# A change to a kernel

A Trainium2 kernel in Tile for eight cores. Each change is traced through the code before it is run; then its result is given, and at the end why.

## The inputs

From the reference program:

~~~python
kernel_name = 'mk_conv_preact_d1_conv_nchw768_a461b6'
_drawn_inputs = setup_float32
def setup_float32(seed: int = 0):
    np.random.seed(seed)
    _w = jnp.asarray
    def _rec_inputs():
        import jax
        import jax.numpy as jnp
        _gk = jax.random.key(0)
        x = -0.0001538 + 1 * jax.random.normal(jax.random.fold_in(_gk, 1), (8, 768, 32, 32), jnp.float32)
        return x
    x = _rec_inputs()
    def _L0_conv_setup():
        import jax, jax.numpy as jnp
        import numpy as np
        HEADS = 12
        key = jax.random.key(0)
        ks = jax.random.split(key, 5)
        B, C, H, W = (8, 768, 32, 32)
        s = 1.0 / np.sqrt(C)
        x = jax.random.normal(ks[0], (B, C, H, W), dtype=jnp.float32)
        Wq = jax.random.normal(ks[1], (C, C), dtype=jnp.float32) * s
        Wk = jax.random.normal(ks[2], (C, C), dtype=jnp.float32) * s
        Wv = jax.random.normal(ks[3], (C, C), dtype=jnp.float32) * s
        Wp = jax.random.normal(ks[4], (C, C), dtype=jnp.float32) * s
        return {'x': x, 'Wq': Wq, 'Wk': Wk, 'Wv': Wv, 'Wp': Wp}
    _L0_conv_all = _L0_conv_setup()
    _L0_conv_in = {k: v for k, v in _L0_conv_all.items() if k in ('Wq', 'Wk', 'Wv', 'Wp', )}
    del _L0_conv_all
    return {
        "x": x,
        "L0_conv_Wq": _L0_conv_in["Wq"],
        "L0_conv_Wk": _L0_conv_in["Wk"],
        "L0_conv_Wv": _L0_conv_in["Wv"],
        "L0_conv_Wp": _L0_conv_in["Wp"],
    }
def setup_float32(seed=0):
    import zlib
    import numpy as np
    out = dict(_drawn_inputs(seed))
    spreads = {}
    factors = {}
    for name, (base, spread) in spreads.items():
        noise = np.random.default_rng([zlib.crc32(name.encode()), seed]).standard_normal(out[name].shape)
        drawn = base * np.exp(spread * noise) if base else spread * noise
        out[name] = jnp.asarray(drawn.astype(out[name].dtype))
    for name, factor in factors.items():
        out[name] = (out[name] * factor).astype(out[name].dtype)
    return out
def setup_inputs():
    return {k: jnp.asarray(v).astype(jnp.bfloat16) for k, v in setup_float32(0).items()}
~~~

## The kernel

This version passes the check below.

~~~python
from contextlib import ExitStack
import ml_dtypes
import numpy as np
import concourse.bass as bass
import concourse.tile as tile
from concourse import bass_isa, mybir
from concourse.kernels.custom_comms.operand import get_peer_info
from concourse.libnrt import PhysicalAddress
from concourse.replica_groups import logical_to_physical_core_id
BF = mybir.dt.bfloat16
F32 = mybir.dt.float32
I32 = mybir.dt.int32
AF = mybir.ActivationFunctionType
ALU = mybir.AluOpType
AX = mybir.AxisListType
ENG = mybir.EngineType
CHUNKS = [(0, 512), (512, 256), (768, 256)]
SAFE = 1120.0
def input_shard_spec():
    return {"x": (("core_a", "core_b", "hbm"), None, None, None)}
def kernel(tc, ins, outs):
    nc = tc.nc
    xd = ins["x"].rearrange("o (p j) h w -> p (o j) (h w)", j=6)
    outd = outs[0].rearrange("b (p j) h w -> p b j (h w)", j=6)
    wd = {k: ins["L0_conv_W" + k] for k in "qkvp"}
    ident_d = nc.inline_tensor(np.eye(128).astype(ml_dtypes.bfloat16), name="ident_c")
    grp = np.kron(np.eye(32), np.full((4, 4), 1.0 / 24)).astype(np.float32)
    grp_d = nc.inline_tensor(grp, name="grp_c")
    es = ExitStack()
    pers = es.enter_context(tc.sbuf_pool(name="pers", bufs=1))
    psS = es.enter_context(tc.psum_pool(name="psS", bufs=2))
    psV = es.enter_context(tc.psum_pool(name="psV", bufs=1))
    psM = es.enter_context(tc.psum_pool(name="psM", bufs=2))
    ptp = es.enter_context(tc.sbuf_pool(name="ptp", bufs=6))
    atp = es.enter_context(tc.sbuf_pool(name="atp", bufs=7))
    smp = es.enter_context(tc.sbuf_pool(name="smp", bufs=2))
    sqp = es.enter_context(tc.sbuf_pool(name="sqp", bufs=6))
    xsp = es.enter_context(tc.sbuf_pool(name="xsp", bufs=1))
    early = ExitStack()
    ep = early.enter_context(tc.sbuf_pool(name="early", bufs=1))
    x = pers.tile([128, 6, 1024], BF, name="x")
    ident = pers.tile([128, 128], BF, name="ident")
    Gm = pers.tile([128, 128], F32, name="G")
    kT = pers.tile([128, 6, 1024], BF, name="kT")
    qT = pers.tile([128, 6, 1024], BF, name="qT")
    V = pers.tile([128, 8, 12, 65], BF, name="V")
    aT = pers.tile([128, 6, 1024], BF, name="aT")
    WpT = pers.tile([128, 6, 768], BF, name="WpT")
    xn = pers.tile([128, 6, 1024], BF, name="xn")
    WT = {"q": pers.tile([128, 6, 768], BF, name="WTq")}
    for k in "kv":
        WT[k] = ep.tile([128, 6, 768], BF, name="WT" + k)
    Wn = {k: ep.tile([128, 24, 192], BF, name="Wn" + k) for k in "kqvp"}
    ok = pers.tile([128, 3, 6], F32, name="ok")
    okc = pers.tile([128, 3], F32, name="okc")
    flag = {c: pers.tile([128, 1], I32, name="flag%d" % c) for c in (0, 1)}
    kn = pers.tile([128, 6], F32, name="kn")
    def load_w(k, c0, c1):
        for P in range(4):
            if k == "p":
                src = wd[k].rearrange("(C k) (ci P i) -> P k C ci i", k=32, P=4, i=32)[P]
                for ci in range(6):
                    nc.sync.dma_start(out=Wn[k][32 * P : 32 * P + 32, c0:c1, 32 * ci : 32 * ci + 32], in_=src[:, c0:c1, ci, :])
            else:
                src = wd[k].rearrange("(C k) (P e) -> P k C e", k=32, P=4)[P]
                nc.sync.dma_start(out=Wn[k][32 * P : 32 * P + 32, c0:c1, :], in_=src[:, c0:c1, :])
    PEW = [("k", 0), ("q", 0), ("v", 0), ("v", 1), ("v", 2)]
    Wf = {u: ep.tile([128, 768], BF, name="Wf%s%d" % u) for u in PEW}
    nc.sync.dma_start(out=ident[:], in_=ident_d[:, :])
    for j in range(6):
        nc.sync.dma_start(out=x[:, j, :], in_=xd[:, j, :])
    for k, t in PEW[:2]:
        nc.sync.dma_start(out=Wf[(k, t)][:], in_=wd[k][128 * t : 128 * t + 128, :])
    nc.sync.dma_start(out=Gm[:], in_=grp_d[:, :])
    for k, t in PEW[2:]:
        nc.sync.dma_start(out=Wf[(k, t)][:], in_=wd[k][128 * t : 128 * t + 128, :])
    load_w("k", 4, 12)
    load_w("q", 4, 12)
    load_w("k", 12, 24)
    load_w("q", 12, 24)
    load_w("v", 12, 24)
    load_w("p", 0, 24)
    epst = pers.tile([128, 1], F32, name="epst")
    nc.gpsimd.memset(epst[:], 1e-5)
    warm = pers.tile([128, 1], F32, name="warm")
    nc.scalar.activation(warm[:], epst[:], AF.Sqrt)
    sel = {"k": pers.tile([128, 2], BF, name="selk"), "q": pers.tile([128, 2], BF, name="selq")}
    for k, val in (("k", 1.0), ("q", 64.0)):
        nc.gpsimd.memset(sel[k][:], 0.0)
        for h in range(2):
            nc.gpsimd.memset(sel[k][64 * h : 64 * h + 64, h : h + 1], val)
    nc.gpsimd.memset(V[:, :, :, 64:65], 1.0)
    nc.gpsimd.memset(aT[:], 0.0)
    done = {("k", 0), ("q", 0), ("v", 0), ("v", 1), ("v", 2)}
    def wt_unit(k, t):
        def go():
            if k == "p":
                src = Wn[k][:, 4 * t : 4 * t + 4, :].rearrange("p C (j i) -> p j C i", j=6)
                dst = WpT
            else:
                src = Wn[k][:, 4 * t : 4 * t + 4, :].rearrange("p C (i j) -> p j C i", j=6)
                dst = WT[k]
            for j in range(6):
                nc.vector.transpose(dst[:, j, 128 * t : 128 * t + 128], src[:, j])
            done.add((k, t))
        return go
    ms = tc.manual_schedule(engines={ENG.PE, ENG.Activation, ENG.DVE})
    ms.__enter__()
    DT, AT = (0, 2, 4, 5), (1, 3)
    st = pers.tile([128, 8, 6], F32, name="st")
    sa = pers.tile([128, 4], F32, name="sa")
    junk = ep.tile([128, 1024], BF, name="junk")
    for i, j in enumerate(DT):
        for h in range(2):
            nc.vector.bn_stats(st[:, 2 * i + h, :], x[:, j, 512 * h : 512 * h + 512])
    for i, j in enumerate(AT):
        nc.scalar.activation(junk[:], x[:, j, :], AF.Copy, accum_out=sa[:, i : i + 1])
        nc.scalar.activation(junk[:], x[:, j, :], AF.Square, accum_out=sa[:, 2 + i : 3 + i])
    wu = psV.tile([128, 512], F32, name="pv1")
    def warm_pe(n):
        for _ in range(n):
            nc.tensor.matmul(wu[:], ident[:], x[:, 0, 0:512], start=True, stop=True)
    def pe_wt(u, pool, name):
        k, t = u
        pm = pool.tile([128, 6, 128], BF, name=name)
        for j in range(6):
            nc.tensor.transpose(pm[:, j, :], Wf[u][:, j:768:6], ident[:])
        return WT[k][:, :, 128 * t : 128 * t + 128], pm[:]
    warm_pe(10)
    for u in PEW[:2]:
        d, s = pe_wt(u, psM, "mt")
        nc.scalar.activation(d, s, AF.Copy)
    vw = [pe_wt(PEW[2], psS, "S"), pe_wt(PEW[3], psS, "S")]
    nc.scalar.activation(*vw[0], AF.Copy)
    sb = pers.tile([128, 2], F32, name="sb")
    nc.vector.tensor_reduce(sb[:], sa[:].rearrange("p (s i) -> p s i", i=2), axis=AX.X, op=ALU.add)
    nc.vector.tensor_scalar(sb[:], sb[:], 1.0 / 1024, None, op0=ALU.mult)
    mv = pers.tile([128, 2], F32, name="mv")
    nc.vector.bn_aggr(mv[:], st[:])
    m2 = pers.tile([128, 2], F32, name="m2")
    nc.vector.scalar_tensor_tensor(mv[:, 1:2], mv[:, 0:1], mv[:, 0:1], mv[:, 1:2], op0=ALU.mult, op1=ALU.add)
    nc.vector.scalar_tensor_tensor(m2[:], mv[:], 4.0, sb[:], op0=ALU.mult, op1=ALU.add)
    gps = psV.tile([128, 2], F32, name="pv0")
    nc.tensor.matmul(gps[:], Gm[:], m2[:], start=True, stop=True)
    warm_pe(4)
    gs = pers.tile([128, 2], F32, name="gs")
    nc.vector.tensor_copy(gs[:], gps[:])
    nvar = pers.tile([128, 1], F32, name="nvar")
    nc.vector.scalar_tensor_tensor(nvar[:], gs[:, 0:1], gs[:, 0:1], gs[:, 1:2], op0=ALU.mult, op1=ALU.subtract)
    sd = pers.tile([128, 1], F32, name="sd")
    nc.scalar.activation(sd[:], nvar[:], AF.Sqrt, bias=epst[:], scale=-1.0)
    rstd = pers.tile([128, 1], F32, name="rstd")
    nc.vector.reciprocal(rstd[:], sd[:])
    nmr = pers.tile([128, 1], F32, name="nmr")
    nc.vector.scalar_tensor_tensor(nmr[:], gs[:, 0:1], -1.0, rstd[:], op0=ALU.mult, op1=ALU.mult)
    XO = (0, 1, 2, 3, 4, 5)
    for h in range(2):
        cs = slice(512 * h, 512 * h + 512)
        for j in XO:
            if j in (2, 5):
                nc.scalar.activation(xn[:, j, cs], x[:, j, cs], AF.Identity, bias=nmr[:], scale=rstd[:])
            else:
                nc.vector.tensor_scalar(xn[:, j, cs], x[:, j, cs], gs[:, 0:1], rstd[:], op0=ALU.subtract, op1=ALU.mult)
    nc.scalar.activation(*vw[1], AF.Copy)
    nc.scalar.activation(warm[:], epst[:], AF.Exp)
    def evac_k(pair, n0, w, pm):
        nc.vector.tensor_copy(kT[:, pair, n0 : n0 + w], pm)
    def evac_q(pair, n0, w, pm):
        nc.scalar.activation(qT[:, pair, n0 : n0 + w], pm, AF.Copy, scale=0.125)
    def qk_unit(k, pair, n0, w):
        def go():
            pm = psM.tile([128, w], F32, name="mt")
            for j in range(6):
                nc.tensor.matmul(pm[:], WT[k][:, j, pair * 128 : pair * 128 + 128], xn[:, j, n0 : n0 + w], start=j == 0, stop=j == 5)
            (evac_k if k == "k" else evac_q)(pair, n0, w, pm[:])
            sq_unit(k, pair, n0, w)
        return go
    def v_unit(half, mt):
        def go():
            pm = psM.tile([128, 6, 64], F32, name="mt")
            for j in range(6):
                nc.tensor.matmul(pm[:], xn[:, j, mt * 128 : mt * 128 + 128], WT["v"][:, j, half * 384 : half * 384 + 384], start=j == 0, stop=j == 5)
            nc.scalar.activation(V[:, mt, half * 6 : half * 6 + 6, 0:64], pm[:], AF.Copy)
        return go
    sqs = {}
    def sq_unit(k, pair, n0, w):
        t = sqp.tile([128, w], BF, name="sq")
        src = (kT if k == "k" else qT)[:, pair, n0 : n0 + w]
        nc.vector.tensor_tensor(t[:], src, src, op=ALU.mult)
        sqs[(k, pair, n0)] = t
    def norm_unit(pair):
        def go():
            pm = psM.tile([128, 24], F32, name="mt")
            for i, (k, n0) in enumerate((("k", 0), ("k", 512), ("q", 0))):
                for b in range(4):
                    o = 8 * i + 2 * b
                    nc.tensor.matmul(pm[:, o : o + 2], sqs[(k, pair, n0)][:, 128 * b : 128 * b + 128], sel[k][:], start=True, stop=True)
            m = smp.tile([128, 2], F32, name="nm")
            nc.vector.tensor_reduce(m[:, 0:1], pm[:, 0:16], axis=AX.X, op=ALU.max)
            nc.vector.tensor_reduce(m[:, 1:2], pm[:, 16:24], axis=AX.X, op=ALU.max)
            a = smp.tile([128, 2], F32, name="na")
            nc.gpsimd.partition_all_reduce(a[:], m[:], 128, bass_isa.ReduceOp.max)
            nas[(0, pair)] = a
        return go
    nas = {}
    def norm_cmp(pair):
        a = nas.pop((0, pair))
        nc.vector.tensor_scalar(ok[:, 0, pair : pair + 1], a[:, 0:1], a[:, 1:2], SAFE, op0=ALU.add, op1=ALU.is_le)
        nc.vector.tensor_copy(kn[:, pair : pair + 1], a[:, 0:1])
    def norm_hi_unit(pair):
        def go():
            pm = psM.tile([128, 2, 4], F32, name="mt")
            for b in range(4):
                nc.tensor.matmul(pm[:, b // 2, 2 * (b % 2) : 2 * (b % 2) + 2], sqs[("q", pair, 512 + 256 * (b // 2))][:, 128 * (b % 2) : 128 * (b % 2) + 128], sel["q"][:], start=True, stop=True)
            m = smp.tile([128, 2], F32, name="nm")
            nc.vector.tensor_reduce(m[:], pm[:], axis=AX.X, op=ALU.max)
            a = smp.tile([128, 2], F32, name="na")
            nc.gpsimd.partition_all_reduce(a[:], m[:], 128, bass_isa.ReduceOp.max)
            nas[(1, pair)] = a
        return go
    def norm_hi_cmp(pair):
        a = nas.pop((1, pair))
        nc.vector.tensor_scalar(ok[:, 1:3, pair], a[:], kn[:, pair : pair + 1], SAFE, op0=ALU.add, op1=ALU.is_le)
    def exact(n0, w):
        with tc.For_i(0, 6, 1) as pi:
            ks = xsp.tile([128, 1024], BF, name="xk")
            nc.vector.tensor_copy(ks[:], kT[:, bass.ds(pi, 1), :])
            with tc.For_i(0, w, 128) as nn:
                qs = xsp.tile([128, 128], BF, name="xq")
                nc.vector.tensor_copy(qs[:], qT[:, bass.ds(pi, 1), bass.ds(nn + n0, 128)])
                at = xsp.tile([128, 128], BF, name="xat")
                for h in range(2):
                    r = slice(64 * h, 64 * h + 64)
                    sp = [psM.tile([128, 512], F32, name="mt") for _ in range(2)]
                    mx = xsp.tile([128, 2], F32, name="mx")
                    z = xsp.tile([128, 2], F32, name="z")
                    for i in range(2):
                        nc.tensor.matmul(sp[i][:], qs[r, :], ks[r, 512 * i : 512 * i + 512], start=True, stop=True)
                        nc.vector.tensor_reduce(mx[:, i : i + 1], sp[i][:], axis=AX.X, op=ALU.max)
                    nm = xsp.tile([128, 1], F32, name="xnm")
                    nc.vector.tensor_scalar(nm[:], mx[:, 0:1], mx[:, 1:2], -1.0, op0=ALU.max, op1=ALU.mult)
                    p = xsp.tile([128, 2, 512], BF, name="xp")
                    for i in range(2):
                        nc.scalar.activation(p[:, i, :], sp[i][:], AF.Exp, bias=nm[:], accum_out=z[:, i : i + 1])
                    tp = psM.tile([128, 8, 128], BF, name="mt")
                    for mt in range(8):
                        nc.tensor.transpose(tp[:, mt, :], p[:, mt // 4, 128 * (mt % 4) : 128 * (mt % 4) + 128], ident[:])
                    pt = xsp.tile([128, 8, 128], BF, name="xpt")
                    nc.vector.tensor_copy(pt[:], tp[:])
                    o = psM.tile([128, 64], F32, name="mt")
                    for mt in range(8):
                        nc.tensor.matmul(o[:], pt[:, mt, :], V[:, mt, bass.ds(2 * pi + h, 1), 0:64], start=mt == 0, stop=mt == 7)
                    rz = xsp.tile([128, 1], F32, name="xrz")
                    nc.vector.tensor_tensor(rz[:], z[:, 0:1], z[:, 1:2], op=ALU.add)
                    nc.vector.reciprocal(rz[:], rz[:])
                    nc.vector.tensor_scalar(at[:, r], o[:], rz[:], None, op0=ALU.mult)
                tq = psM.tile([128, 128], BF, name="mt")
                nc.tensor.transpose(tq[:], at[:], ident[:])
                nc.vector.tensor_copy(aT[:, bass.ds(pi, 1), bass.ds(nn + n0, 128)], tq[:])
    gate = {}
    def guard_flag(g, cs):
        a, b = cs[0], cs[-1] + 1
        nc.vector.tensor_reduce(okc[:, a : a + 1], ok[:, a:b, :], axis=AX.XY, op=ALU.min)
        for c in cs[1:]:
            nc.vector.tensor_copy(okc[:, c : c + 1], okc[:, a : a + 1])
        nc.vector.tensor_copy(flag[g][:], okc[:, a : a + 1])
    def guard_load(g):
        gate[g] = nc.values_load(flag[g][0:1, 0:1], min_val=0, max_val=1)
    def guard(g, cs):
        with tc.If(gate[g] == 0, preferred_fallthrough_block=False):
            exact(CHUNKS[cs[0]][0], sum(CHUNKS[c][1] for c in cs))
    macros = []
    for c, (n0, w) in enumerate(CHUNKS):
        nbs = w // 128
        for pair in range(6):
            blocks = [(mt, nb) for mt in range(8) for nb in range(nbs)]
            slots = [blocks[i : i + 4] for i in range(0, len(blocks), 4)]
            for i in range(0, len(slots), 2):
                macros.append((c, pair, slots[i : i + 2], i == 0, i + 2 >= len(slots)))
    NM = len(macros)
    first, last, fmt = {}, {}, {}
    for i, (c, pair, sl, _, _) in enumerate(macros):
        first.setdefault((c, pair), i)
        last[(c, pair)] = i
        for q in sl:
            for mt, nb in q:
                fmt.setdefault((c, pair, mt), i)
    nph1 = first[(1, 0)]
    order = []
    serial = [0]
    def add(dl, ea, cost, fn, req=()):
        serial[0] += 1
        order.append((dl, serial[0], ea, cost, fn, req))
    state, pvt, attn = {}, {}, {}
    seq = []
    for t in range(1, 6):
        seq += [("k", t), ("q", t)]
        if t == 2:
            seq += [("v", 3), ("v", 4), ("v", 5)]
    ids = {}
    for i, (k, t) in enumerate(seq):
        add(0.9 * i + (1 if i else 0), max(0, int(0.9 * i)), 0, wt_unit(k, t))
        ids[(k, t)] = serial[0]
    for t in range(6):
        add(13 + 1.5 * t, int(13 + 1.5 * t), 0, wt_unit("p", t))
    for mt in range(3, 8):
        add(fmt[(0, 0, mt)] + 1, 0, 1180, v_unit(0, mt))
    for mt in range(8):
        add(fmt[(0, 3, mt)] + 0.9, 0, 1180, v_unit(1, mt), [("v", 3), ("v", 4), ("v", 5)])
    now = [0]
    def then(unit, dl, cost, fn):
        def go():
            unit()
            add(dl, now[0] + 1, cost, fn)
        return go
    for pair in range(6):
        f = first[(0, pair)]
        if pair:
            add(f - 4.5, max(0, f - 7), 1580, qk_unit("k", pair, 0, 512), [("k", pair)])
            add(f - 3.5, max(0, f - 7), 1580, qk_unit("k", pair, 512, 512), [("k", pair)])
            add(f - 2.5, max(0, f - 7), 1580, then(qk_unit("q", pair, 0, 512), f - 1.5, 350, then(norm_unit(pair), f - 0.5, 0, lambda p=pair: norm_cmp(p))), [("q", pair)])
        f = first[(1, pair)]
        add(f - 3.5, nph1 - 6 + pair // 2, 790, qk_unit("q", pair, 512, 256), [("q", pair)])
        add(f - 2.5, nph1 - 6 + pair // 2, 790, then(qk_unit("q", pair, 768, 256), f - 1.5, 120, then(norm_hi_unit(pair), f - 0.5, 0, lambda p=pair: norm_hi_cmp(p))))
    G = {0: last[(0, 5)] + 1, 1: first[(1, 5)] + 3}
    for g, cs in ((0, [0]), (1, [1, 2])):
        for dt, f in ((-3, lambda g=g, cs=cs: guard_flag(g, cs)), (-2, lambda g=g: guard_load(g)), (0, lambda g=g, cs=cs: guard(g, cs))):
            add(G[g] + dt, G[g] + dt, 0, f)
    def tr_unit(c, pair):
        n0, w = CHUNKS[c]
        nbs = w // 128
        def go():
            pm = psM.tile([128, w], BF, name="mt")
            for nb in range(nbs):
                nc.tensor.transpose(pm[:, nb * 128 : nb * 128 + 128], attn[(c, pair)][:, nb, :], ident[:])
            d = aT[:, pair, n0 : n0 + w]
            done.add(("t", c, pair))
            nc.vector.scalar_tensor_tensor(d, pm[:], okc[:, c : c + 1], d, op0=ALU.mult, op1=ALU.add)
        return go
    for c, (n0, w) in enumerate(CHUNKS):
        for pair in range(6):
            e = max(last[(c, pair)] + 2, G[min(c, 1)] + 0.5 + pair // 2)
            add(e + 0.5, e, 66 * w / 128, tr_unit(c, pair))
    def S_mms(k):
        c, pair, slots, _, _ = macros[k]
        n0, w = CHUNKS[c]
        for si, sl in enumerate(slots):
            sp = psS.tile([128, 2, 512], F32, name="S")
            runs = []
            for i, (mt, nb) in enumerate(sl):
                if runs and runs[-1][0] == mt:
                    runs[-1][3] += 1
                else:
                    runs.append([mt, nb, i, 1])
            for mt, nb, i, cnt in runs:
                for h in range(2):
                    r = slice(64 * h, 64 * h + 64)
                    nc.tensor.matmul(
                        sp[:, h, i * 128 : (i + cnt) * 128],
                        kT[r, pair, mt * 128 : mt * 128 + 128],
                        qT[r, pair, n0 + nb * 128 : n0 + (nb + cnt) * 128],
                        start=True, stop=True,
                    )
            pt = ptp.tile([128, 2, 512], BF, name="PT")
            nc.scalar.activation(pt[:], sp[:], AF.Exp, scale=ok[:, c, pair : pair + 1])
            state[(k, si)] = pt
    def PV_mms(k):
        c, pair, slots, isf, isl = macros[k]
        n0, w = CHUNKS[c]
        nbs = w // 128
        if isf:
            pvt[0] = psV.tile([128, nbs, 65], F32, name="pv0")
            pvt[1] = psV.tile([128, nbs, 65], F32, name="pv1")
        for si, sl in enumerate(slots):
            pt = state.pop((k, si))
            for i, (mt, nb) in enumerate(sl):
                for h in range(2):
                    nc.tensor.matmul(
                        pvt[h][:, nb, :],
                        pt[:, h, i * 128 : i * 128 + 128],
                        V[:, mt, 2 * pair + h, :],
                        start=(mt == 0 and nb == 0), stop=(mt == 7 and nb == nbs - 1),
                        skip_group_check=True,
                    )
        if isl:
            at = atp.tile([128, nbs, 128], BF, name="attn")
            for h in range(2):
                rc = smp.tile([128, nbs, 1], F32, name="rc%d" % h)
                nc.vector.reciprocal(rc[:], pvt[h][:, :, 64:65])
                nc.vector.tensor_tensor(at[:, :, 64 * h : 64 * h + 64], pvt[h][:, :, 0:64], rc[:].to_broadcast([128, nbs, 64]), op=ALU.mult)
            attn[(c, pair)] = at
    def proj_unit(c, j, n0, w):
        def go():
            assert done.issuperset(("t", c, p) for p in range(6))
            pm = psM.tile([128, w], F32, name="mt")
            for ci in range(6):
                nc.tensor.matmul(pm[:], WpT[:, ci, j : 768 : 6], aT[:, ci, n0 : n0 + w], start=ci == 0, stop=ci == 5)
            nc.vector.tensor_tensor(x[:, j, n0 : n0 + w], pm[:], x[:, j, n0 : n0 + w], op=ALU.add)
        return go
    pk = psM.tile([128, 512], F32, name="mt")
    pq = psM.tile([128, 512], F32, name="mt")
    for j in XO:
        nc.tensor.matmul(pk[:], WT["k"][:, j, 0:128], xn[:, j, 0:512], start=j == 0, stop=j == 5)
        nc.tensor.matmul(pq[:], WT["q"][:, j, 0:128], xn[:, j, 0:512], start=j == 0, stop=j == 5)
    evac_k(0, 0, 512, pk[:])
    evac_q(0, 0, 512, pq[:])
    sq_unit("k", 0, 0, 512)
    sq_unit("q", 0, 0, 512)
    d, s = pe_wt(PEW[4], psS, "S")
    nc.vector.tensor_copy(d, s)
    qk_unit("k", 0, 512, 512)()
    wt_unit(*seq[0])()
    order.remove(next(f for f in order if f[1] == ids[seq[0]]))
    v_unit(0, 0)()
    v_unit(0, 1)()
    norm_unit(0)()
    v_unit(0, 2)()
    norm_cmp(0)
    def rate(k):
        by = {}
        for f in order:
            d = max(int(f[0]), k + 1)
            by[d] = by.get(d, 0.0) + f[3]
        for c, v in unborn.items():
            by[NM] = by.get(NM, 0.0) + v
        tot, best = 0.0, 0.0
        for d in sorted(by):
            tot += by[d]
            best = max(best, tot / (min(d, NM) - k))
        return best
    def pump(k, lim):
        goal, used = rate(k) if k < NM else 0.0, 0.0
        while True:
            order.sort()
            f = next((g for g in order if g[2] <= k), None)
            if f is None or (f[0] > lim and used + 0.5 * f[3] >= goal):
                break
            while not done.issuperset(f[5]):
                need = next(u for u in f[5] if u not in done)
                f = next(g for g in order if g[1] == ids[need])
            order.remove(f)
            f[4]()
            used += f[3]
    rvs = {}
    unborn = {c: 36 * CHUNKS[c][1] * 0.513 for c in (0, 1)}
    for k in range(NM):
        now[0] = k
        if k == nph1:
            early.close()
            lp = es.enter_context(tc.sbuf_pool(name="late", bufs=1))
            for c, (n0, w) in enumerate(CHUNKS):
                for j in range(6):
                    rvs[(c, j)] = lp.tile([128, 7, w], BF, name="rv_%d_%d" % (c, j))
        for c in (0, 1):
            if k == max(last[(c, 5)] + 2, G[c] + 4):
                unborn.pop(c)
                for j in range(6):
                    for o in range(0, CHUNKS[c][1], 256):
                        add(NM, k, 790, proj_unit(c, j, CHUNKS[c][0] + o, 256))
        S_mms(k)
        if k:
            PV_mms(k - 1)
        pump(k, k + 1)
    PV_mms(NM - 1)
    pump(NM + 10, NM + 10)
    for j in range(6):
        proj_unit(2, j, *CHUNKS[2])()
    ms.__exit__(None, None, None)
    pieces = [(c, j) for c in range(len(CHUNKS)) for j in range(6)]
    with tc.collective(replica_groups=[list(range(8))], shared_outs=[rvs[p][:] for p in pieces], sems=len(pieces)) as cc:
        for arm in tc.SwitchCoreId([ENG.Pool, ENG.SP], n=128):
            r = arm.logical % 8
            base = arm.logical - r
            pas = [PhysicalAddress.from_phys(logical_to_physical_core_id(base + i, arm.node_id_4), node_id=arm.node_id_4) for i in range(8)]
            if r == 0:
                cc.wait_entry_barrier(synchronizes=[rvs[p][:] for p in pieces])
                infos = [get_peer_info(pas[i], pas[0]) for i in range(1, 8)]
                tot = sum(bin(i.peer_dma_mask).count("1") for i in infos)
                for i, (c, j) in enumerate(pieces):
                    n0, w = CHUNKS[c]
                    nc.sync.dma_start(out=outd[:, 0, j, n0 : n0 + w], in_=x[:, j, n0 : n0 + w])
                    cc.wait_inc(cc.sems[i], tot, acquire=[rvs[(c, j)][:]])
                    nc.sync.dma_start(out=outd[:, 1:8, j, n0 : n0 + w], in_=rvs[(c, j)][:])
            else:
                pi = get_peer_info(pas[r], pas[0])
                for i, (c, j) in enumerate(pieces):
                    n0, w = CHUNKS[c]
                    cc.remote_dma(rvs[(c, j)][:, r - 1, :], x[:, j, n0 : n0 + w], remote_sem=cc.sems[i], pid=pi.peer_pid, routing_id=pi.peer_routing_id, dma_engine_mask=pi.peer_dma_mask)
    es.close()
~~~

## The check

Each version is built for the chip and then run in the instruction-level simulator with its race detector on. The run must end, and the outputs must be finite and agree with the reference within bounds. A version can fail by a data race, a semaphore race, a deadlock, NaN or inf, wrong values, a read of memory that it has not written, or a refusal by the build. The simulator fills memory that was never written with NaN and refuses most reads of bytes that still belong to an earlier tile. Tile gives a tile its slot at its first write; tiles of one tag take their slots in the order in which the code first writes them, while other ready work may be reordered; a deadlock over slots is found when the kernel is built.

## Change 1, to the kernel above

~~~diff
--- before.py
+++ after.py
@@ -32,7 +32,8 @@
     psV = es.enter_context(tc.psum_pool(name="psV", bufs=1))
     psM = es.enter_context(tc.psum_pool(name="psM", bufs=2))
     ptp = es.enter_context(tc.sbuf_pool(name="ptp", bufs=6))
-    atp = es.enter_context(tc.sbuf_pool(name="atp", bufs=7))
+    atp0 = es.enter_context(tc.sbuf_pool(name="atp0", bufs=6))
+    atp1 = es.enter_context(tc.sbuf_pool(name="atp1", bufs=6))
     smp = es.enter_context(tc.sbuf_pool(name="smp", bufs=2))
     sqp = es.enter_context(tc.sbuf_pool(name="sqp", bufs=6))
     xsp = es.enter_context(tc.sbuf_pool(name="xsp", bufs=1))
@@ -52,8 +53,8 @@
         WT[k] = ep.tile([128, 6, 768], BF, name="WT" + k)
     Wn = {k: ep.tile([128, 24, 192], BF, name="Wn" + k) for k in "kqvp"}
     ok = pers.tile([128, 3, 6], F32, name="ok")
-    okc = pers.tile([128, 3], F32, name="okc")
-    flag = {c: pers.tile([128, 1], I32, name="flag%d" % c) for c in (0, 1)}
+    okc = pers.tile([128, 1], F32, name="okc")
+    flag = pers.tile([128, 1], I32, name="flag")
     kn = pers.tile([128, 6], F32, name="kn")
     def load_w(k, c0, c1):
         for P in range(4):
@@ -221,54 +222,53 @@
     def norm_hi_cmp(pair):
         a = nas.pop((1, pair))
         nc.vector.tensor_scalar(ok[:, 1:3, pair], a[:], kn[:, pair : pair + 1], SAFE, op0=ALU.add, op1=ALU.is_le)
-    def exact(n0, w):
+    def exact():
+        qs = [xsp.tile([128, 128], BF, name="xq%d" % h) for h in range(2)]
+        for h in range(2):
+            nc.vector.memset(qs[h][:], 0.0)
         with tc.For_i(0, 6, 1) as pi:
-            ks = xsp.tile([128, 1024], BF, name="xk")
-            nc.vector.tensor_copy(ks[:], kT[:, bass.ds(pi, 1), :])
-            with tc.For_i(0, w, 128) as nn:
-                qs = xsp.tile([128, 128], BF, name="xq")
-                nc.vector.tensor_copy(qs[:], qT[:, bass.ds(pi, 1), bass.ds(nn + n0, 128)])
+            with tc.For_i(0, 1024, 128) as nn:
                 at = xsp.tile([128, 128], BF, name="xat")
                 for h in range(2):
                     r = slice(64 * h, 64 * h + 64)
+                    nc.vector.tensor_copy(qs[h][r, :], qT[r, bass.ds(pi, 1), bass.ds(nn, 128)])
                     sp = [psM.tile([128, 512], F32, name="mt") for _ in range(2)]
                     mx = xsp.tile([128, 2], F32, name="mx")
                     z = xsp.tile([128, 2], F32, name="z")
                     for i in range(2):
-                        nc.tensor.matmul(sp[i][:], qs[r, :], ks[r, 512 * i : 512 * i + 512], start=True, stop=True)
+                        nc.tensor.matmul(sp[i][:], qs[h][:], kT[:, bass.ds(pi, 1), 512 * i : 512 * i + 512], start=True, stop=True)
                         nc.vector.tensor_reduce(mx[:, i : i + 1], sp[i][:], axis=AX.X, op=ALU.max)
                     nm = xsp.tile([128, 1], F32, name="xnm")
                     nc.vector.tensor_scalar(nm[:], mx[:, 0:1], mx[:, 1:2], -1.0, op0=ALU.max, op1=ALU.mult)
                     p = xsp.tile([128, 2, 512], BF, name="xp")
                     for i in range(2):
                         nc.scalar.activation(p[:, i, :], sp[i][:], AF.Exp, bias=nm[:], accum_out=z[:, i : i + 1])
-                    tp = psM.tile([128, 8, 128], BF, name="mt")
-                    for mt in range(8):
-                        nc.tensor.transpose(tp[:, mt, :], p[:, mt // 4, 128 * (mt % 4) : 128 * (mt % 4) + 128], ident[:])
-                    pt = xsp.tile([128, 8, 128], BF, name="xpt")
-                    nc.vector.tensor_copy(pt[:], tp[:])
                     o = psM.tile([128, 64], F32, name="mt")
-                    for mt in range(8):
-                        nc.tensor.matmul(o[:], pt[:, mt, :], V[:, mt, bass.ds(2 * pi + h, 1), 0:64], start=mt == 0, stop=mt == 7)
+                    for i in range(2):
+                        tp = psM.tile([128, 4, 128], BF, name="mt")
+                        for b in range(4):
+                            nc.tensor.transpose(tp[:, b, :], p[:, i, 128 * b : 128 * b + 128], ident[:])
+                        pt = xsp.tile([128, 4, 128], BF, name="xpt")
+                        nc.vector.tensor_copy(pt[:], tp[:])
+                        for b in range(4):
+                            mt = 4 * i + b
+                            nc.tensor.matmul(o[:], pt[:, b, :], V[:, mt, bass.ds(2 * pi + h, 1), 0:64], start=mt == 0, stop=mt == 7)
                     rz = xsp.tile([128, 1], F32, name="xrz")
                     nc.vector.tensor_tensor(rz[:], z[:, 0:1], z[:, 1:2], op=ALU.add)
                     nc.vector.reciprocal(rz[:], rz[:])
                     nc.vector.tensor_scalar(at[:, r], o[:], rz[:], None, op0=ALU.mult)
                 tq = psM.tile([128, 128], BF, name="mt")
                 nc.tensor.transpose(tq[:], at[:], ident[:])
-                nc.vector.tensor_copy(aT[:, bass.ds(pi, 1), bass.ds(nn + n0, 128)], tq[:])
+                nc.vector.tensor_copy(aT[:, bass.ds(pi, 1), bass.ds(nn, 128)], tq[:])
     gate = {}
-    def guard_flag(g, cs):
-        a, b = cs[0], cs[-1] + 1
-        nc.vector.tensor_reduce(okc[:, a : a + 1], ok[:, a:b, :], axis=AX.XY, op=ALU.min)
-        for c in cs[1:]:
-            nc.vector.tensor_copy(okc[:, c : c + 1], okc[:, a : a + 1])
-        nc.vector.tensor_copy(flag[g][:], okc[:, a : a + 1])
-    def guard_load(g):
-        gate[g] = nc.values_load(flag[g][0:1, 0:1], min_val=0, max_val=1)
-    def guard(g, cs):
-        with tc.If(gate[g] == 0, preferred_fallthrough_block=False):
-            exact(CHUNKS[cs[0]][0], sum(CHUNKS[c][1] for c in cs))
+    def guard_flag():
+        nc.vector.tensor_reduce(okc[:], ok[:], axis=AX.XY, op=ALU.min)
+        nc.vector.tensor_copy(flag[:], okc[:])
+    def guard_load():
+        gate[0] = nc.values_load(flag[0:1, 0:1], min_val=0, max_val=1)
+    def guard():
+        with tc.If(gate[0] == 0, preferred_fallthrough_block=False):
+            exact()
     macros = []
     for c, (n0, w) in enumerate(CHUNKS):
         nbs = w // 128
@@ -319,13 +319,12 @@
             add(f - 4.5, max(0, f - 7), 1580, qk_unit("k", pair, 0, 512), [("k", pair)])
             add(f - 3.5, max(0, f - 7), 1580, qk_unit("k", pair, 512, 512), [("k", pair)])
             add(f - 2.5, max(0, f - 7), 1580, then(qk_unit("q", pair, 0, 512), f - 1.5, 350, then(norm_unit(pair), f - 0.5, 0, lambda p=pair: norm_cmp(p))), [("q", pair)])
-        f = first[(1, pair)]
-        add(f - 3.5, nph1 - 6 + pair // 2, 790, qk_unit("q", pair, 512, 256), [("q", pair)])
-        add(f - 2.5, nph1 - 6 + pair // 2, 790, then(qk_unit("q", pair, 768, 256), f - 1.5, 120, then(norm_hi_unit(pair), f - 0.5, 0, lambda p=pair: norm_hi_cmp(p))))
-    G = {0: last[(0, 5)] + 1, 1: first[(1, 5)] + 3}
-    for g, cs in ((0, [0]), (1, [1, 2])):
-        for dt, f in ((-3, lambda g=g, cs=cs: guard_flag(g, cs)), (-2, lambda g=g: guard_load(g)), (0, lambda g=g, cs=cs: guard(g, cs))):
-            add(G[g] + dt, G[g] + dt, 0, f)
+        f = nph1 - 6 + 1.6 * pair
+        add(f, nph1 - 8, 790, qk_unit("q", pair, 512, 256), [("q", pair)])
+        add(f + 0.8, nph1 - 8, 790, then(qk_unit("q", pair, 768, 256), f + 2, 120, then(norm_hi_unit(pair), f + 3, 0, lambda p=pair: norm_hi_cmp(p))))
+    GD = nph1 + 5
+    for dt, f in ((-2, guard_flag), (-1, guard_load), (0, guard)):
+        add(GD + dt, GD + dt, 0, f)
     def tr_unit(c, pair):
         n0, w = CHUNKS[c]
         nbs = w // 128
@@ -335,11 +334,11 @@
                 nc.tensor.transpose(pm[:, nb * 128 : nb * 128 + 128], attn[(c, pair)][:, nb, :], ident[:])
             d = aT[:, pair, n0 : n0 + w]
             done.add(("t", c, pair))
-            nc.vector.scalar_tensor_tensor(d, pm[:], okc[:, c : c + 1], d, op0=ALU.mult, op1=ALU.add)
+            nc.vector.scalar_tensor_tensor(d, pm[:], okc[:], d, op0=ALU.mult, op1=ALU.add)
         return go
     for c, (n0, w) in enumerate(CHUNKS):
         for pair in range(6):
-            e = max(last[(c, pair)] + 2, G[min(c, 1)] + 0.5 + pair // 2)
+            e = max(last[(c, pair)] + 2, GD + 0.5 + (pair // 3 if c == 0 else 2))
             add(e + 0.5, e, 66 * w / 128, tr_unit(c, pair))
     def S_mms(k):
         c, pair, slots, _, _ = macros[k]
@@ -383,7 +382,7 @@
                         skip_group_check=True,
                     )
         if isl:
-            at = atp.tile([128, nbs, 128], BF, name="attn")
+            at = (atp0 if c == 0 else atp1).tile([128, nbs, 128], BF, name="attn")
             for h in range(2):
                 rc = smp.tile([128, nbs, 1], F32, name="rc%d" % h)
                 nc.vector.reciprocal(rc[:], pvt[h][:, :, 64:65])
@@ -452,7 +451,7 @@
                 for j in range(6):
                     rvs[(c, j)] = lp.tile([128, 7, w], BF, name="rv_%d_%d" % (c, j))
         for c in (0, 1):
-            if k == max(last[(c, 5)] + 2, G[c] + 4):
+            if k == max(last[(c, 5)] + 3, GD + 3):
                 unborn.pop(c)
                 for j in range(6):
                     for o in range(0, CHUNKS[c][1], 256):
~~~

### Trace

1. The diff by hunks.
 - Pools: `atp` (7 slots) becomes `atp0` and `atp1` (6 each).
 - `okc` shrinks to [128, 1] and the two flags become one.
 - `exact()`: covers all 1024 columns, has zeroed `xq0`/`xq1`, reads `kT` directly, and splits `tp`/`pt` into two halves under tags `mt`/`xpt`.
 - `guard_flag/load/guard`: one guard, reducing all of `ok` [128, 3, 6].
 - Schedule: the high-q units get new deadlines `f = nph1 - 6 + 1.6 * pair`, and the guard sits at `GD = nph1 + 5`.
 - `tr_unit`: uses `okc[:]`, with new earliest times.
 - `attn` comes from `atp0` or `atp1`.
 - Projection units are born at `max(last[(c, 5)] + 3, GD + 3)`.

2. Constants. Chunk 0 has 4 macros per pair, chunks 1 and 2 have 2 each. So NM = 48, nph1 = 24, last(0,5) = 23, last(1,5) = 35, last(2,5) = 47, GD = 29.

3. `attn` slots. Chunk 0 writes 6 tiles into 6 slots and never reuses one. In `atp1`, tile (2,p) is first written at k = 38 + 2p, while tile (1,p) is read by its `tr_unit` at k = 32 to 37. The seventh write finds a released slot, so this closes.

4. `exact()` operands. `qs[h]` is zeroed over 128 partitions and then only rows `r` are written, so a 128-deep contraction with `kT` adds zeros for the other head. The `bass.ds(pi, 1)` moving operand has the form that `V[:, mt, bass.ds(...), 0:64]` already had. First writes on tag `mt` run sp0, sp1, tp, o, tp, with two slots. The first `tp` follows the Exp of sp0, `o` follows that of sp1, and the second `tp` follows the copy of the first. At most two are live, so no slot cycle appears. `o` is one accumulation group, and the transposes land in the other slot's bank, so its bits survive.

5. Transposes against the guard. For chunk 0, e is 29.5 or 30.5, so the units run at k = 30 and 31, after the guard at 29. Projections of chunk 0 are born at 32 and those of chunk 1 at 38, where the last (1,5) transpose ran at 37. The assertion on `done` holds.

6. Who writes `ok` before `guard_flag`? `nc.vector.tensor_reduce(okc[:], ok[:], ...)` reads all 18 columns. Columns `ok[:, 1:3, pair]` come only from `norm_hi_cmp(pair)`. For pair 5, f = 26: q512 has deadline 26, q768 26.8, norm_hi 28, cmp 29. `guard_flag` is added with deadline and earliest time both 27. `then` sets the earliest time of each follower to `now[0] + 1`. So cmp(5) precedes the flag only if q768(5) runs at k ≤ 24, norm_hi(5) at k ≤ 25 and cmp(5) at k ≤ 26. Can the pacing in `pump` run that far ahead?

7. `pump(k, k+1)` takes the lowest deadline among units with `g[2] <= k`. It stops when the deadline is past k+1 and used + half the cost reaches `rate(k)`. The early work tracked by hand:
 - k = 0 runs the three pair-1 units (4740).
 - k = 3 finishes v(0,7) and k512 of pair 2.
 - Pair 3's q0 runs at 7, and v(1,·) runs between 8 and 14.
 - Pair 4's q0 runs at 11.
 - Pair 5's k0 runs at 13, and at k = 14 v(1,6) and v(1,7) use 2360.
 - k = 15: goal 1580, one unit, k512(5). k = 16: goal 1580, q0(5).
 The high-q units, legal from 16, therefore start at 17.

8. High-q units by hand:
 - k = 17: goal 1930: q512(0), norm(5), q768(0).
 - k = 18: goal about 1017: cmp(5) of the low half, q512(1), norm_hi(0); q768(1) would give 910 + 395, stop.
 - k = 19: goal 1053: q768(1), cmp_hi(0).
 - k = 20: goal 1245: q512(2), norm_hi(1).
 - k = 21: goal 1580: q768(2), cmp_hi(1), q512(3).
 - k = 22: goal about 1017: norm_hi(2), q768(3).
 - k = 23: goal 1093: cmp_hi(2), q512(4), norm_hi(3).
 - k = 24: goal 2370/2 = 1185: q768(4), cmp_hi(3); q512(5) gives 790 + 395 = 1185, which meets the goal, stop.
 - k = 25: goal 1700: q512(5), norm_hi(4), q768(5).
 - k = 26: cmp_hi(4) and norm_hi(5) run, the latter adding cmp_hi(5) with deadline 29 and earliest time 27.
 - k = 27: the sorted list has `guard_flag` at 27 ahead of cmp_hi(5) at 29. The flag is issued first.
 Even had the tie at k = 24 gone the other way, q768(5) would have met 1580 + 395 against 1185 and waited until 25.

9. Consequence. DVE is under `manual_schedule`, so the reduce is issued with `ok[:, 1, 5]` and `ok[:, 2, 5]` not yet written by anything. `ok` has no memset; its other 16 columns are written by then. A dependency tracker can only make the later comparison wait for the read, and cannot supply the data earlier. The reduce thus takes memory still holding the NaN fill, on every core. `okc` and `flag` derive from it, and every `tr_unit` multiplies by `okc`.

10. Other readers of `ok`: `S_mms(24)` needs pair 0, compared at 19, and `S_mms(26)` needs pair 1, compared at 21; pair 5 is needed only at 34. These close. `sq` tiles: the most alive is about four of six, so that closes too.

11. Weighing. Slots, operands and transposes hold. The certain fault, fixed by the program order, is the guard's reduce over two never-written columns. It should surface as a read of unwritten memory.

Verdict before the run: it reads memory that it has not written, or goes out of bounds (chance of passing: 6 in 100).

### Result

The version read memory that it had not written, or went out of bounds.

~~~text
concourse.bass_interp.WorkerFailure: Worker process crashed during simulation: 1 (exit code 1), 2 (exit code 1), 3 (exit code 1), 4 (exit code 1), 5 (exit code 1), 6 (exit code 1), 7 (exit code 1), 8 (exit code 1)
Worker 1 raised RuntimeError: Attempt to read data for sbuf tensor ok_143 (id: 22) accessed memory that's partially uninitialized
(The other workers' errors are in this exception's `raised`, and on stderr.)
~~~

## Trying a fix

Step 8 of the trace found this fault: the message's `ok_143` is the `ok` tile, and columns `ok[:, 1, 5]` and `ok[:, 2, 5]` are its uninitialized part. `guard_flag` is due at 27, `norm_hi_cmp(5)` at 29. The flag has to move to 29; memset would only invent a passing comparison.

~~~diff
--- before.py
+++ after.py
@@ -323,5 +323,5 @@
         add(f, nph1 - 8, 790, qk_unit("q", pair, 512, 256), [("q", pair)])
         add(f + 0.8, nph1 - 8, 790, then(qk_unit("q", pair, 768, 256), f + 2, 120, then(norm_hi_unit(pair), f + 3, 0, lambda p=pair: norm_hi_cmp(p))))
-    GD = nph1 + 5
+    GD = nph1 + 7
     for dt, f in ((-2, guard_flag), (-1, guard_load), (0, guard)):
         add(GD + dt, GD + dt, 0, f)
~~~

Deadlines force q768(5) by 26, norm_hi(5) by 27 and its comparison by 28; the flag now follows at 29, load at 30, guard at 31. Chunk 0 transposes run at 32 and 33, its projections are born at 34. Chunk 1 transposes end at 37, before birth at 38, and free `atp1` before 38. Later transpose deadlines alter pacing slightly; a slot cycle or a fault hidden behind the first read remains possible, though neither appears in the counts. Chance of passing: 87 in 100.

The patched version passed the check.

The run confirms that the read of unwritten memory is gone and that no fault hidden behind it shows; the patched version was not run on a chip. The patch cures the order, by deadlines and not by a dependency. It gives up two macros: guard at 31 instead of 29, chunk 0 projections born at 34 instead of 32. "The flag has to move to 29" is too strict: lowering the high-q deadlines instead would also put the last comparison ahead of the flag.

"are its uninitialized part": the message names no columns; these are the ones the trace derives. "memset would only invent a passing comparison": a fill of 0 would instead force `exact()` and zero `okc`.

## Why change 1 failed

`pump` issues the lowest deadline among ready units, and `guard_flag` lists no requirement, so only deadlines and earliest times put it after the comparisons. Before the change they did: the flag for row 0 was due at 21 and its last comparison at 19.5, the flag for rows 1 and 2 at 34 and theirs at 33.5.

The fault is real on a chip too: the reduce would take leftover bytes of `ok`, and `okc` and the flag with them decide `exact()` and scale every attention block.

The trace in hindsight. The trace's forecast was right. Step 6 and the k = 27 line of step 8 decided it. The result settles that the flag went ahead of at least one comparison. The step-by-step pacing of steps 7 and 8 is an estimate that the message does not confirm; that the missing columns were pair 5's is likely, not shown. The patched version does not rest on that pacing, since its order follows from the deadlines and earliest times alone.

Step 10 names only some of the other readers: chunk 2 reads `ok[:, 2, pair]` too, from macro 36 on. Its conclusion stands, since those reads come later.

To carry over. When a guard that reduces a whole tile is moved or merged in a deadline-ordered schedule, compare its deadline and earliest time with those of the last unit writing any column, including followers created by `then`.
